# Two-branch transformer block: global attention, windowed attention, MLP and gating

A Trainium2 kernel in raw Bass, and a series of changes to it. Each change is traced through the code, then its result is given.

The kernel normalises 4096 tokens, runs causal global attention with an output projection, then two rounds of windowed local attention and an MLP, and gates the result with SiLU. Each stage is a function that allocates its own on-chip tensors and gives each engine it uses its own instruction stream, ordered against the others by counting semaphores. In local_attention_layer a loop of NI + 4 trips pipelines pairs of 128-token windows: project fills the two BP banks, squares and turn read them, and the normalised queries and keys land in QK. score_max builds window scores in the four banks of SU, row_max takes their maxima on the vector engine, and score_turned rebuilds transposed scores in SU less the maximum, which weights exponentiates. Waits on max_done, exp_done, rope_done, sq_done and similar counters guard every reuse of a bank.

## The inputs

The reference program's inputs, by name, type and shape:

~~~text
L0_attn_x: float32 [1, 4096, 256]
L0_attn_Wq: float32 [256, 256]
L0_attn_bq: float32 [256]
L0_attn_Wk: float32 [256, 256]
L0_attn_bk: float32 [256]
L0_attn_Wv: float32 [256, 256]
L0_attn_bv: float32 [256]
L0_attn_Wo: float32 [256, 256]
L0_attn_bo: float32 [256]
L0_ffn_wqkv: float32 [2, 256, 1536]
L0_ffn_q_scale: float32 [2, 64]
L0_ffn_k_scale: float32 [2, 64]
L0_ffn_wo: float32 [2, 512, 256]
L0_ffn_ln_g: float32 [2, 256]
L0_ffn_ln_b: float32 [2, 256]
L0_ffn_w1: float32 [2, 256, 1364]
L0_ffn_b1: float32 [2, 1364]
L0_ffn_w2: float32 [2, 682, 256]
L0_ffn_b2: float32 [2, 256]
~~~

## The kernel

This version passes the check below. Parts that the changes do not touch are left out, as marked.

~~~python
from contextlib import ExitStack, contextmanager
import concourse.bass as bass
from concourse import mybir
F32 = mybir.dt.float32
BF16 = mybir.dt.bfloat16
F32R = mybir.dt.float32r
ALU = mybir.AluOpType
ACT = mybir.ActivationFunctionType
AX = mybir.AxisListType
P = 128
S = 4096
E = 256
NT = S // P
C = 512
NC = S // C
TPC = C // P
EC = E // P
EPS = 1e-5
MASKED = -1e30
H, D = 16, 16
GH = 4
G = H // GH
DV = D + 1
NPART = 2
KQ = 3 * D
KM = KQ + NPART
ROWS = 64
VW = 32
LH, LD = 8, 64
INNER = LH * LD
DEPTH = 2
HID = E * 4 * 2 // 3
HC = (HID + P - 1) // P
HP = HC * P
# ... lines 35 to 42 left out
def semaphores(nc, prefix=""):
    taken = []
    def sem(name):
        taken.append(nc.alloc_semaphore(prefix + name))
# ... lines 47 to 50 left out
def layer_norm_and_project(nc, ctx0, X, x, w_qkv, b_cols, b_v, cos, sin, ident, k_parts, q_parts, v_aug, ones, nulls):
    with ExitStack() as ctx:
        def sb(name, shape, dt=F32):
            return ctx.enter_context(nc.sbuf_tensor(name, shape, dt))
# ... lines 55 to 75 left out
        ps_t = ctx.enter_context(nc.psum_tensor("pps_t", [P, EC, C], F32))
        ps_p = ctx.enter_context(nc.psum_tensor("pps_p", [P, 2, 2, C], F32))
        ps_v = ctx.enter_context(nc.psum_tensor("pps_v", [P, TPC, E], F32))
# ... lines 79 to 102 left out
        NG = 4
        block = ctx.enter_context(nc.Block())
        @block.sync
        def _(sp):
            for c in range(NC):
                sp.dma_start(X[:, c * TPC:(c + 1) * TPC, :],
                             x[c * C:(c + 1) * C, :].rearrange("(a p) e -> p a e", p=P)).then_inc(x_in[c], 16)
                if c == 0:
                    for dst, src in ((w_sb[:, :, :], w_qkv), (bc_sb[:, :], b_cols), (bv_sb[:, :], b_v),
                                     (id_sb[:, :], ident), (cos_sb[:, :], cos), (sin_sb[:, :], sin)):
                        sp.dma_start(dst, src).then_inc(w_in, 16)
            def chunk(c):
                token, tile = (c * C, c * TPC) if isinstance(c, int) else (sp.snap(c * C), sp.snap(c * TPC))
# ... lines 116 to 137 left out
        def _(pool):
            pool.memset(one[:, :], 1.0).then_inc(one_set, 1)
            pool.memset(none[:, :], 0.0).then_inc(none_set, 1)
            pool.memset(half[:, :], -0.5).then_inc(half_set, 1)
            pool.wait_ge(half_set, 1)
            for c in range(NC):
                pool.wait_ge(aggr_done, c * TPC + TPC)
                pool.tensor_scalar(ve[:, c * TPC:(c + 1) * TPC], mv[:, c * TPC:(c + 1) * TPC, 1], EPS, None, ALU.add).then_inc(pool_ve, 1)
                pool.wait_ge(pool_ve, c + 1)
                pool.tensor_tensor(rstd[:, c * TPC:(c + 1) * TPC], ve[:, c * TPC:(c + 1) * TPC], half[:, :], ALU.pow).then_inc(rstd_done, 1)
            def chunk(c):
                for g in range(NG):
                    n = c * NG + g
                    b = g % 2
                    pool.wait_ge(rope_done, 2 * n + 2)
                    pool.tensor_tensor(rot[:, b, :], ta[:, b, :], tb[:, b, :], ALU.add).then_inc(rot_done, 1)
                    pool.wait_ge(rot_done, n + 1)
                    pool.wait_ge(p1_done, n + 1)
                    pool.tensor_tensor(parts[:, b, 1, :], rot[:, b, :], parts[:, b, 0, :].bitcast(F32), ALU.subtract
                                       ).then_inc(p2_done, 1)
            repeat(pool, NC, chunk)
        @block.scalar
        def _(act):
            def chunk(c):
                act.wait_ge(xn_done, c * TPC + TPC)
                upto(act, t_done, c)
                act.activation(xs[:, :, :], X[:, bass.ds(c * TPC, TPC), :], ACT.Copy).then_inc(xs_done, 1)
                act.wait_ge(t_done, c + 1)
                upto(act, v_done, c)
                act.activation(xT[:, :, :], ps_t[:, :, :], ACT.Copy).then_inc(xT_done, 1)
                for g in range(NG):
                    n = c * NG + g
                    b = g % 2
                    act.wait_ge(rot_done, n + 1)
                    upto(act, parts_out[b], 16 * NPART * (c * 2 + g // 2))
                    act.activation(parts[:, b, 0, :], rot[:, b, :], ACT.Copy).then_inc(p1_done, 1)
            repeat(act, NC, chunk)
        @block.tensor
        def _(pe):
            pe.wait_ge(w_in, 6 * 16)
            def chunk(c):
                pe.wait_ge(xs_done, c + 1)
                upto(pe, xT_done, c)
                for a in range(TPC):
                    for e in range(EC):
                        last = pe.transpose(ps_t[:, e, a * P:(a + 1) * P], xs[:, a, e * P:(e + 1) * P], id_sb[:, :])
                last.then_inc(t_done, 1)
                pe.wait_ge(xT_done, c + 1)
                for g in range(NG):
                    n = c * NG + g
                    upto(pe, rope_done, c * (2 * NG) + max(0, 2 * (g - 1)))
                    col = (g // 2) * 2 * E + (g % 2) * P
                    for s in range(2):
                        for e in range(EC):
                            last = pe.matmul(ps_p[:, g % 2, s, :], w_sb[:, e, col + s * E:col + s * E + P], xT[:, e, :],
                                             start=(e == 0), stop=(e == EC - 1))
                    last.then_inc(p_done, 1)
                upto(pe, vsb_done, c)
                for a in range(TPC):
                    for e in range(EC):
                        last = pe.matmul(ps_v[:, a, :], xT[:, e, a * P:(a + 1) * P], w_sb[:, e, 4 * E:5 * E],
                                         start=(e == 0), stop=(e == EC - 1))
                last.then_inc(v_done, 1)
            repeat(pe, NC, chunk)
        @block.vector
        def _(dve):
            dve.memset(v_sb[:, :, :, D:DV], 1.0).then_inc(ones_set, 1)
            for c in range(NC):
# ... lines 206 to 210 left out
                for a in range(TPC):
                    dve.wait_ge(stat_done, c * TPC + a + 1)
                    dve.bn_aggr(mv[:, c * TPC + a, :], stats[:, a, :]).then_inc(aggr_done, 1)
            dve.wait_ge(aggr_done, NT)
            for c in range(NC):
                dve.wait_ge(rstd_done, c + 1)
# ... lines 217 to 244 left out
def pace(order):
    AHEAD = 3
    PAIRS = GH // 2
# ... lines 248 to 274 left out
def global_attention(nc, k_parts, q_parts, v_aug, o_raw, ident, ones, nulls, identb, mask_k, mask_q):
    with ExitStack() as ctx:
        def sb(name, shape, dt=F32):
            return ctx.enter_context(nc.sbuf_tensor(name, shape, dt))
        sem = ctx.enter_context(semaphores(nc))
        PAIRS = GH // 2
        QR, SR, PR = 3, 3, 3
# ... lines 282 to 295 left out
        slots = [ctx.enter_context(nc.psum_tensor(f"ps_s{i}", [P, 2, C], F32)) for i in range(SR)]
        ps_t = ctx.enter_context(nc.psum_tensor("ps_t", [P, C], F32))
        ps_o = ctx.enter_context(nc.psum_tensor("ps_o", [P, C], F32))
# ... lines 299 to 317 left out
        NB = len(order)
        first, plan = pace(order)
        NSTEP = len(plan)
# ... lines 321 to 353 left out
        def _(sp):
            for dst, src in ((id_f, ident), (id_b, identb), (mk_sb, mask_k), (mq_sb, mask_q)):
                sp.dma_start(dst[:, :], src).then_inc(const_in, 16)
            for i in range(2):
                for x in range(2):
                    sp.dma_start(kst[i][ROWS * x + KQ:ROWS * x + KM, :, :].bitcast(F32),
                                 ones.rearrange("a (p n) -> a p n", p=PAIRS)).then_inc(const_in, 16)
                    sp.dma_start(kst[i][ROWS * x + KM:ROWS * x + ROWS, :, :].bitcast(F32),
                                 nulls[0:ROWS - KM, :].rearrange("a (p n) -> a p n", p=PAIRS)).then_inc(const_in, 16)
            def load_k(g, j):
                cols = slice(j * C, (j + 1) * C)
# ... lines 365 to 408 left out
        def _(pool):
            pool.memset(zero[:, :], 0.0).then_inc(zero_set, 1)
            pool.wait_ge(zero_set, 1)
            for b in range(NB):
                p = b % 2
                pool.wait_ge(negm_done, b + 1)
                if b >= 2:
                    pool.wait_ge(turned, b - 1)
                pool.tensor_tensor(msplit[:, p, :, 0], negm[:, p, :], zero[:, :], ALU.add).then_inc(m1_done, 1)
                pool.wait_ge(m1_done, b + 1)
                pool.tensor_tensor(msplit[:, p, :, 1], negm[:, p, :], msplit[:, p, :, 0].bitcast(F32), ALU.subtract
                                   ).then_inc(split_done, 1)
        @block.scalar
        def _(act):
            def take_sums(b):
                act.wait_ge(pv_done, 2 * last_step[b] + 2)
                if b >= 2:
                    act.wait_ge(o_out[b % 2], 16 * (b // 2))
                act.activation(o_sb[:, b % 2, :], ps_o[:, :], ACT.Copy).then_inc(o_done, 1)
            for s, (b, g, j, i, _, _) in enumerate(plan):
                off = max(0, i - TPC * j) * P
                if s >= PR:
                    act.wait_ge(pv_done, 2 * (s - PR) + 2)
                for hp in range(2):
                    n = 2 * s + hp
                    act.wait_ge(scored, n + 1)
                    act.activation(probs[:, s % PR, 2 * hp:2 * hp + 2, off:C], slots[place["score", n] % SR][:, :, off:C],
                                   ACT.Exp, scale=float(D) ** -0.5).then_inc(exp_done, 1)
                if i == 0 and b > 0:
                    take_sums(b - 1)
            take_sums(NB - 1)
# ... lines 440 to 470 left out
        def _(pe):
            pe.wait_ge(const_in, 12 * 16)
            pe.wait_ge(o_zero, 1)
            seen_k = set()
            seen_q = set()
            def need_k(g, j):
                for jj in range(j + 1):
                    if (g, jj) not in seen_k:
                        seen_k.add((g, jj))
                        pe.wait_ge(k_in[g % 2][jj], 16 * 5 * (g // 2 + 1))
            def free(at):
                if at >= SR:
                    kind, n = filled[at - SR]
                    pe.wait_ge(max_read if kind == "max" else exp_done, n + 1)
            def do(unit):
                b = unit[1]
# ... lines 487 to 564 left out
def project_out(nc, y_rows, o_raw, w_o, b_o, bcast):
    with ExitStack() as ctx:
        def sb(name, shape, dt=F32):
            return ctx.enter_context(nc.sbuf_tensor(name, shape, dt))
# ... lines 569 to 575 left out
        Y = sb("oy", [P, NT, E])
        ps_d = ctx.enter_context(nc.psum_tensor("ops_d", [P, G, C], F32))
        ps_y = ctx.enter_context(nc.psum_tensor("ops_y", [P, TPC, 512], F32))
# ... lines 579 to 588 left out
        def _(sp):
            sp.dma_start(wo_sb[:, :, :], w_o).then_inc(const_in, 16)
            sp.dma_start(bo_sb[:, :], b_o).then_inc(const_in, 16)
            sp.dma_start(sel[:, :], bcast).then_inc(const_in, 16)
            for c in range(NC):
                upto(sp, on_done, c * G)
                sp.dma_start(raw[:, :, :], o_raw[:, c:c + 1, :, :].rearrange("g c p n -> p g (c n)")
                             ).then_inc(raw_in, 16)
                if c >= 1:
                    sp.wait_ge(y_out, c * TPC)
                    sp.dma_start(y_rows[:, (c - 1) * TPC:c * TPC, :], Y[:, (c - 1) * TPC:c * TPC, :]).then_inc(y_stored, 16)
            sp.wait_ge(y_out, NC * TPC)
            sp.dma_start(y_rows[:, NT - TPC:NT, :], Y[:, NT - TPC:NT, :]).then_inc(y_stored, 16)
            sp.wait_ge(y_stored, 16 * NC)
        @block.tensor
        def _(pe):
            pe.wait_ge(const_in, 48)
            def chunk(c):
                pe.wait_ge(raw_in, 16 * c + 16)
                upto(pe, rec_done, c * G)
                for g in range(G):
                    pe.matmul(ps_d[:, g, :], sel[:, :], raw[:, g, :], start=True, stop=True).then_inc(den_done, 1)
                upto(pe, y_out, c * TPC)
                for a in range(TPC):
                    for g in range(G):
                        if a == 0:
                            pe.wait_ge(on_done, c * G + g + 1)
                        last = pe.matmul(ps_y[:, a, 0:E], on[:, g, a * P:(a + 1) * P], wo_sb[:, g, :],
                                         start=(g == 0), stop=(g == G - 1))
                    last.then_inc(y_done, 1)
            repeat(pe, NC, chunk)
        @block.vector
        def _(dve):
            dve.wait_ge(const_in, 48)
            def chunk(c):
                for g in range(G):
                    dve.wait_ge(den_done, c * G + g + 1)
                    dve.reciprocal(rec[:, g, :], ps_d[:, g, :]).then_inc(rec_done, 1)
                upto(dve, y_done, c * TPC)
                for g in range(G):
                    dve.wait_ge(rec_done, c * G + g + 1)
                    dve.tensor_tensor(on[:, g, :], raw[:, g, :], rec[:, g, :], ALU.mult).then_inc(on_done, 1)
                for a in range(TPC):
                    dve.wait_ge(y_done, c * TPC + a + 1)
                    dve.tensor_tensor(Y[:, bass.ds(c * TPC + a, 1), :].rearrange("p a e -> p (a e)"),
                                      ps_y[:, a, 0:E], bo_sb[:, :], ALU.add).then_inc(y_out, 1)
            repeat(dve, NC, chunk)
def product3(pe, out, a_hi, a_lo, b_hi, b_lo, start, stop):
    pe.matmul(out, a_hi, b_hi, start=start, stop=False)
    pe.matmul(out, a_hi, b_lo, start=False, stop=False)
    return pe.matmul(out, a_lo, b_hi, start=False, stop=stop)
def local_attention_layer(nc, layer, X, w_qkv, w_o, rope, scale_cols, ident, identb, window_mask):
    with ExitStack() as ctx:
        def sb(name, shape, dt=F32):
            return ctx.enter_context(nc.sbuf_tensor(f"a{layer}_{name}", shape, dt))
        sem = ctx.enter_context(semaphores(nc, f"a{layer}_"))
        def psum(name, shape):
            return ctx.enter_context(nc.psum_tensor(f"a{layer}_{name}", shape, F32))
        OC = INNER // P
        NI = NT // 2
        N2 = 2 * P
        RW, PR, VR = 6, 4, 10
        HQ = LD // 2
        wq_hi, wq_lo = (sb(f"wq{i}", [P, EC, 3 * INNER], F32R) for i in "hl")
        wo_hi, wo_lo = (sb(f"wo{i}", [P, OC, E], F32R) for i in "hl")
        id_sb = sb("id", [P, P])
        idb_sb = sb("idb", [P, P], BF16)
        mask = sb("mask", [P, 2 * N2], BF16)
        sc_sb = sb("sc", [P, 4])
        nsc = sb("nsc", [P, 4])
        half = sb("half", [P, 2 * 16])
        blocks = sb("blocks", [P, HQ])
        ones = sb("ones", [P, HQ])
        row1 = sb("row1", [P, P], F32R)
        tab = sb("tab", [P, 4, N2])
        hT_hi, hT_lo = (sb(f"hT{i}", [P, 2, EC, N2 + 1], F32R) for i in "hl")
        t = sb("t", [P, 2, 2, 2, N2])
        rot = sb("rot", [P, 4, 2, N2])
# ... lines 667 to 671 left out
        QK = sb("QK", [P, 8, RW * P])
        V = sb("V", [P, VR, INNER])
# ... lines 674 to 676 left out
        PT = sb("PT", [P, PR, 4, 2 * N2])
# ... lines 678 to 681 left out
        SU = psum("SU", [P, 4, 512])
        BP = [psum(f"BP{i}", [P, 2, N2]) for i in range(2)]
# ... lines 684 to 696 left out
        def win(w):
            return 0 <= w < NT
        def last_pair(kb):
            return min((kb + 1) // 2, NI - 1)
        def spans(w, n):
            a = w % RW
            if a + n <= RW:
                return [(a * P, 0, n * P)]
            return [(a * P, 0, (RW - a) * P), (0, (RW - a) * P, (a + n - RW) * P)]
        block = ctx.enter_context(nc.Block())
        @block.sync
        def _(sp):
            sp.dma_start(stage[:, 0:EC * 3 * INNER], w_qkv).then_inc(wq_in, 16)
            for dst, src in ((id_sb[:, :], ident), (idb_sb[:, :], identb), (mask[:, :], window_mask), (sc_sb[:, :], scale_cols)):
                sp.dma_start(dst, src).then_inc(const_in, 16)
            sp.wait_ge(wh_done, 1)
            sp.wait_ge(wl_done, 1)
            sp.dma_start(stage[:, 0:OC * E], w_o).then_inc(wo_in, 16)
            for k in range(NI):
                if k >= 1:
                    sp.wait_ge(rope_done, 16 * k)
                sp.dma_start(tab[:, :, :], rope[:, k, :, :]).then_inc(tab_in, 16)
        @block.gpsimd
        def _(pool):
# ... lines 721 to 724 left out
            for k in range(NI + 4):
# ... lines 726 to 733 left out
                if live(k):
                    for g in range(4):
# ... lines 736 to 739 left out
                        pool.tensor_tensor(rot[:, g, :, :].rearrange("p a b -> p (a b)"),
                                           t[:, n % 2, 0, :, :].rearrange("p a b -> p (a b)"),
                                           t[:, n % 2, 1, :, :].rearrange("p a b -> p (a b)"), ALU.add).then_inc(rot_done, 1)
                    pool.wait_ge(ssc_done, k + 1)
                    if k >= 1:
# ... lines 745 to 748 left out
        def _(act):
# ... lines 750 to 754 left out
            act.wait_ge(set_done, 10)
            def weights(kb):
                for b in range(2):
                    act.wait_ge(s2_done, kb + 1)
                    if b == 0 and kb >= PR:
                        act.wait_ge(av_done, 2 * (last_pair(kb - PR) + 1))
                    w = N2 if kb + 1 < NT else P
                    act.activation(PT[:, kb % PR, 2 * b:2 * b + 2, :].rearrange("p i (q c) -> p i q c", q=2)[:, :, :, 0:w],
                                   SU[:, 2 * b:2 * b + 2, :].rearrange("p i (q c) -> p i q c", q=2)[:, :, :, 0:w],
                                   ACT.Exp).then_inc(exp_done, 1)
            def turn_max(w):
                act.wait_ge(mt_done, w + 1)
                if w >= RW:
                    act.wait_ge(s2_done, w - RW + 1)
                act.activation(negm[:, :, (w % RW) * P:(w % RW + 1) * P], B7[:, 0:N2].rearrange("p (q c) -> p q c", q=2), ACT.Copy
                               ).then_inc(nm_done, 1)
# ... lines 771 to 775 left out
            def squares(n):
                act.wait_ge(p_done, n + 1)
                if n >= 4:
                    act.wait_ge(ss_done, n // 4)
                act.activation(sq[:, n % 4, :, :], BP[n % 2][:, :, :], ACT.Square).then_inc(sq_done, 1)
            for k in range(NI + 4):
                p = k - 4
# ... lines 783 to 819 left out
                if live(k):
                    act.wait_ge(ss_done, k + 1)
                    if k >= 1:
                        act.wait_ge(sst_done, k)
                    act.activation(sse[:, :], B6[:, 0:N2], ACT.Copy).then_inc(sse_done, 1)
                if win(2 * k - 2):
                    turn_max(2 * k - 2)
        @block.tensor
        def _(pe):
            pe.wait_ge(const_in, 64)
            pe.wait_ge(wh_done, 2)
            pe.wait_ge(wl_done, 2)
            pe.wait_ge(set_done, 10)
            def mask_unit():
                for i in range(4):
                    pe.matmul(SU[:, i, :], idb_sb[:, :], mask[:, :], start=True, stop=False, skip_group_check=True)
            def score_max(w):
                if w >= 1:
                    pe.wait_ge(max_done, 2 * w)
                if w >= 3:
                    pe.wait_ge(exp_done, 2 * (w - 2))
                mask_unit()
                a = (w % RW) * P
                for q in range(2):
                    pe.wait_ge(nrm_done, 2 * (w // 2) + q + 1)
                    for d in range(2):
                        for at, off, n in (spans(w - 1, 2) if w else [(0, P, P)]):
                            for i in range(4):
                                rows = slice(32 * i, 32 * i + 32)
                                last = pe.matmul(SU[:, i, q * N2 + off:q * N2 + off + n], QK[rows, 4 * q + d, a:a + P],
                                                 QK[rows, 4 * q + 2 + d, at:at + n], start=False, stop=(d == 1),
                                                 tile_position=(32 * i, 0), skip_group_check=True)
                last.then_inc(s1_done, 1)
            def score_turned(kb):
                pe.wait_ge(max_done, 2 * min(kb + 3, NT))
                if kb >= 1:
                    pe.wait_ge(exp_done, 2 * kb)
                pe.wait_ge(nm_done, min(kb + 2, NT))
                mask_unit()
                a = (kb % RW) * P
                runs = spans(kb, 2 if kb + 1 < NT else 1)
                for q in range(2):
                    for at, off, n in runs:
                        for i in range(4):
                            rows = slice(32 * i, 32 * i + 32)
                            pe.matmul(SU[:, i, q * N2 + off:q * N2 + off + n], row1[rows, :], negm[rows, q, at:at + n],
                                      start=False, stop=False, tile_position=(32 * i, 0), skip_group_check=True)
                for q in range(2):
                    for d in range(2):
                        for at, off, n in runs:
                            for i in range(4):
                                rows = slice(32 * i, 32 * i + 32)
                                last = pe.matmul(SU[:, i, q * N2 + off:q * N2 + off + n], QK[rows, 4 * q + 2 + d, a:a + P],
                                                 QK[rows, 4 * q + d, at:at + n], start=False, stop=(d == 1),
                                                 tile_position=(32 * i, 0), skip_group_check=True)
                last.then_inc(s2_done, 1)
            def turn_max(w):
                pe.wait_ge(ml_done, w + 1)
                if w >= 1:
                    pe.wait_ge(nm_done, w)
                k = (w + 3) // 2
                if live(k):
                    pe.wait_ge(hh_done, 2 * (k + 1))
                    pe.wait_ge(hl_done, 2 * (k + 1))
                for q in range(2):
                    last = pe.transpose(B7[:, q * P:(q + 1) * P],
                                        msp[:, w % 2, q, :, :].rearrange("p a b -> p (a b)").bitcast(F32), id_sb[:, :])
                last.then_inc(mt_done, 1)
            def project(k, g):
                n = 4 * k + g
                if g < 2:
                    if k >= 1:
                        pe.wait_ge(nrm_done, 2 * (k - 1) + g + 1)
                else:
                    pe.wait_ge(rope_done, 4 * (n - 1))
                pe.wait_ge(hh_done, 2 * (k + 1))
                pe.wait_ge(hl_done, 2 * (k + 1))
                for d in range(2):
                    col = (g % 2) * INNER + (g // 2) * N2 + d * P
                    for e in range(EC):
                        tok = slice(1 - e, 1 - e + N2)
                        last = product3(pe, BP[g % 2][:, d, :], wq_hi[:, e, col:col + P], wq_lo[:, e, col:col + P],
                                        hT_hi[:, k % 2, e, tok], hT_lo[:, k % 2, e, tok], e == 0, e == EC - 1)
                last.then_inc(p_done, 1)
            def values(n):
# ... lines 905 to 914 left out
                for e in range(EC):
                    lo = 1 - e + (n % 2) * P
                    last = product3(pe, B6[:, :], hT_hi[:, k % 2, e, lo:lo + P], hT_lo[:, k % 2, e, lo:lo + P],
                                    wq_hi[:, e, 2 * INNER:3 * INNER], wq_lo[:, e, 2 * INNER:3 * INNER], e == 0, e == EC - 1)
                last.then_inc(v_done, 1)
            def weigh(p, q):
                k = p + 3
                n = 4 * min(k, NI - 1) + 2 + q
                pe.wait_ge(rope_done, 4 * (n + 1))
                if k >= NI:
                    pe.wait_ge(nrm_done, 2 * NI)
                    pe.wait_ge(on_done, 2 * (p - 1) + q + 1)
                if q == 0:
                    pe.wait_ge(exp_done, 2 * (2 * p + 2))
                    pe.wait_ge(vc_done, 2 * p + 2)
                    pe.wait_ge(nm_done, min(2 * k - 1, NT))
                elif live(k):
                    pe.wait_ge(ssc_done, k + 1)
                else:
                    pe.wait_ge(x2_done, k - 3)
                sums = (B7, B6)[q]
# ... lines 936 to 947 left out
            for k in range(NI + 4):
                if win(2 * k - 3):
                    score_max(2 * k - 3)
                if live(k):
                    if k >= 4:
                        pe.wait_ge(rec_done, 2 * (k - 4) + 1)
                    if k >= 2:
                        pe.wait_ge(nm_done, min(2 * k - 3, NT))
                    for e in range(EC):
                        for a in range(2):
                            last = pe.transpose(B7[:, e * N2 + a * P:e * N2 + (a + 1) * P],
                                                X[:, 2 * k + a, e * P:(e + 1) * P], id_sb[:, :])
                    last.then_inc(xt_done, 1)
                if live(k - 1):
                    c = k - 1
                    pe.wait_ge(rnx_done, c + 1)
                    for b in range(2):
                        if k >= 4:
                            pe.wait_ge(on_done, 2 * (k - 4) + b + 1)
                        else:
                            pe.wait_ge(rope_done, 4 * (4 * c + 2 + b + 1))
                        for g in range(2):
                            for a in range(2):
                                last = pe.transpose(BP[b][:, g, a * P:(a + 1) * P],
                                                    rnx[:, 4 * a + 2 * b + g, :, :].rearrange("p h o -> p (h o)"), id_sb[:, :])
                        last.then_inc(bc_done, 1)
                if live(k - 4):
                    p = k - 4
                    pe.wait_ge(olo_done, p + 1)
                    for a in range(2):
                        tok = slice(a * P, (a + 1) * P)
# ... lines 979 to 998 left out
                if live(k):
                    pe.wait_ge(sq_done, 4 * k + 4)
                    pe.wait_ge(vc_done, 2 * k + 2)
                    for d in range(2):
# ... lines 1003 to 1017 left out
        def _(dve):
            dve.memset(blocks[:, :], 0.0).then_inc(clear_done, 1)
            dve.memset(row1[:, :].bitcast(F32), 0.0).then_inc(clear_done, 1)
            dve.wait_ge(clear_done, 2)
            for i in range(4):
                dve.memset(blocks[32 * i:32 * i + 32, i:i + 1], 1.0).then_inc(set_done, 1)
                dve.memset(row1[32 * i:32 * i + 2, :].bitcast(F32), 1.0).then_inc(set_done, 1)
            dve.wait_ge(wh_done, 1)
            dve.tensor_tensor(wq_lo[:, :, :].rearrange("p a b -> p (a b)"), stage[:, 0:EC * 3 * INNER],
                              wq_hi[:, :, :].rearrange("p a b -> p (a b)").bitcast(F32), ALU.subtract).then_inc(wl_done, 1)
            dve.wait_ge(const_in, 64)
            dve.tensor_scalar(nsc[:, :], sc_sb[:, :], -1.0, None, ALU.mult).then_inc(nsc_done, 1)
            dve.wait_ge(wh_done, 2)
            dve.tensor_tensor(wo_lo[:, :, :].rearrange("p a b -> p (a b)"), stage[:, 0:OC * E],
                              wo_hi[:, :, :].rearrange("p a b -> p (a b)").bitcast(F32), ALU.subtract).then_inc(wl_done, 1)
            dve.wait_ge(nsc_done, 1)
            dve.wait_ge(set_done, 10)
            def row_max(w):
                dve.wait_ge(s1_done, w + 1)
                if w >= 2:
                    dve.wait_ge(ml_done, w - 1)
                lo = 0 if w else P
                for b in range(2):
                    dve.tensor_reduce(mx[:, w % 2, 2 * b:2 * b + 2, :],
                                      SU[:, 2 * b:2 * b + 2, :].rearrange("p i (q c) -> p i q c", q=2)[:, :, :, lo:N2],
                                      AX.X, ALU.max).then_inc(max_done, 1)
                dve.wait_ge(max_done, 2 * (w + 1))
                if w >= 2:
                    dve.wait_ge(mt_done, w - 1)
                hi = msp[:, w % 2, :, :, 0].rearrange("p q i -> p i q")
                lo = msp[:, w % 2, :, :, 1].rearrange("p q i -> p i q")
                dve.tensor_scalar(hi, mx[:, w % 2, :, :], -1.0, None, ALU.mult).then_inc(mh_done, 1)
                dve.wait_ge(mh_done, w + 1)
                dve.scalar_tensor_tensor(out=lo, in0=mx[:, w % 2, :, :], scalar=-1.0, in1=hi.bitcast(F32),
                                         op0=ALU.mult, op1=ALU.subtract).then_inc(ml_done, 1)
            def turn(k, g):
                n = 4 * k + g
                dve.wait_ge(sq_done, n + 1)
                if g == 0:
                    dve.wait_ge(tab_in, 16 * (k + 1))
# ... lines 1058 to 1068 left out
            for k in range(NI + 4):
# ... lines 1070 to 1094 left out
                if live(k - 4):
                    p = k - 4
                    dve.wait_ge(wo_done, p + 1)
                    xt = X[:, 2 * p:2 * p + 2, :].rearrange("p a e -> p (a e)")
                    dve.tensor_tensor(xt, B6[:, :], xt, ALU.add).then_inc(x2_done, 1)
                if live(k):
                    turn(k, 0)
# ... lines 1102 to 1104 left out
                if live(k):
# ... lines 1106 to 1110 left out
                    dve.tensor_scalar(ssc[:, :, :, :], B6[:, 0:N2].rearrange("p (a g c) -> p a g c", a=2, g=4)[:, :, :, 0:4],
                                      1e-24, None, ALU.max).then_inc(ssc_done, 1)
                if live(k - 3):
                    p = k - 3
# ... lines 1115 to 1123 left out
def mlp_layer(nc, layer, X, w_1, w_2, b_1, ln_cols, b_2, ident, shift, carry):
    with ExitStack() as ctx:
        def sb(name, shape, dt=F32):
            return ctx.enter_context(nc.sbuf_tensor(f"m{layer}_{name}", shape, dt))
        sem = ctx.enter_context(semaphores(nc, f"m{layer}_"))
        def psum(name, shape):
            return ctx.enter_context(nc.psum_tensor(f"m{layer}_{name}", shape, F32))
# ... lines 1131 to 1154 left out
        UR = 3
# ... lines 1156 to 1169 left out
        def tile(k, a):
            return X[:, bass.ds(k * TPC + a, 1), :]
        block = ctx.enter_context(nc.Block())
        @block.sync
        def _(sp):
            sp.dma_start(stage[:, :], w_1).then_inc(w1_in, 16)
            for dst, src in ((b1_sb, b_1), (ln_sb, ln_cols), (b2_sb, b_2), (id_sb, ident), (sh_sb, shift), (ca_sb, carry)):
                sp.dma_start(dst[:, :], src).then_inc(const_in, 16)
            sp.wait_ge(wh_done, 1)
            sp.wait_ge(wl_done, 1)
            sp.dma_start(stage[:, 0:HC * E], w_2).then_inc(w2_in, 16)
        @block.gpsimd
        def _(pool):
            pool.memset(half[:, :], -0.5).then_inc(half_set, 1)
            pool.wait_ge(half_set, 1)
            def slot(k):
                if live(k):
                    pool.wait_ge(ve_done, k + 1)
                    upto(pool, hn_done, 2 * TPC * k)
                    pool.tensor_tensor(rstd[:, :], ve[:, :], half[:, :], ALU.pow).then_inc(rs_done, 1)
                if live(k - 1):
                    c = k - 1
                    for m in range(HC):
                        pool.wait_ge(uh_done, c * HC + m + 1)
                        if m == 0:
                            upto(pool, y_done, c)
                        pool.tensor_tensor(u_lo[:, m, :], uf[:, m % 2, :], u_hi[:, m, :].bitcast(F32), ALU.subtract
                                           ).then_inc(ul_done, 1)
            slots(pool, slot)
        @block.scalar
        def _(act):
            act.wait_ge(w1_in, 16)
            act.activation(w1_hi[:, :, :].rearrange("p a b -> p (a b)"), stage[:, :], ACT.Copy).then_inc(wh_done, 1)
            act.wait_ge(w2_in, 16)
            act.activation(w2_hi[:, :, :].rearrange("p a b -> p (a b)"), stage[:, 0:HC * E], ACT.Copy).then_inc(wh_done, 1)
            act.wait_ge(const_in, 6 * 16)
            def slot(k):
                if live(k - 1):
                    c = k - 1
                    for m in range(HC):
                        act.wait_ge(um_done, 2 * (c * HC + m) + 1)
                        if m >= 2:
                            act.wait_ge(uf_done, c * HC + m - 1)
                        else:
                            upto(act, uf_done, c * HC)
                        act.activation(gl[:, m % 2, :], bank_u[(2 * m) % UR][:, :], ACT.Gelu,
                                       bias=b1_sb[:, HC + m:HC + m + 1]).then_inc(gl_done, 1)
                if live(k):
                    for e in range(EC):
                        act.wait_ge(th_done, k * EC + e + 1)
                        upto(act, hlo_done, k * EC)
                        act.activation(hf[:, e, :], bank_t[:, e, :], ACT.Identity, scale=ln_sb[:, e:e + 1],
                                       bias=ln_sb[:, EC + e:EC + e + 1]).then_inc(hf_done, 1)
            slots(act, slot)
        @block.tensor
        def _(pe):
            pe.wait_ge(const_in, 6 * 16)
            pe.wait_ge(wh_done, 2)
            pe.wait_ge(wl_done, 2)
            def slot(k):
# ... lines 1230 to 1238 left out
                if live(c):
                    pe.wait_ge(hlo_done, c * EC + EC)
                    pe.wait_ge(hhi_done, c * EC + EC)
                    for m in range(HC):
                        for side in range(2):
                            n = 2 * m + side
                            if n >= UR:
                                mm, ss = (n - UR) // 2, (n - UR) % 2
                                pe.wait_ge(uf_done if ss else gl_done, c * HC + mm + 1)
                            elif n == 0:
                                upto(pe, uf_done, c * HC)
# ... lines 1250 to 1275 left out
        def _(dve):
            for i, (hi, lo, s, n) in enumerate(((w1_hi, w1_lo, w1_in, EC * 2 * HP), (w2_hi, w2_lo, w2_in, HC * E))):
                dve.wait_ge(wh_done, i + 1)
                dve.tensor_tensor(lo[:, :, :].rearrange("p a b -> p (a b)"), stage[:, 0:n],
                                  hi[:, :, :].rearrange("p a b -> p (a b)").bitcast(F32), ALU.subtract).then_inc(wl_done, 1)
            dve.wait_ge(const_in, 6 * 16)
            def slot(k):
                c = k - 1
                if live(k):
# ... lines 1285 to 1293 left out
                    dve.wait_ge(ag_done, TPC * (k + 1))
                    dve.tensor_scalar(ve[:, :], mv[:, :, 1], EPS, None, ALU.add).then_inc(ve_done, 1)
                    dve.wait_ge(rs_done, k + 1)
                    upto(dve, th_done, k * EC)
# ... lines 1298 to 1340 left out
def gate(nc, X, y_rows, x, out):
    with ExitStack() as ctx:
        x0 = ctx.enter_context(nc.sbuf_tensor("f_x0", [P, NT, E], F32))
        sg = ctx.enter_context(nc.sbuf_tensor("f_sg", [P, NT, E], F32))
        pr = ctx.enter_context(nc.sbuf_tensor("f_pr", [P, NT, E], F32))
        Y = ctx.enter_context(nc.sbuf_tensor("f_y", [P, NT, E], F32))
# ... lines 1347 to 1351 left out
        def part(t, c):
            return t[:, c * TPC:(c + 1) * TPC, :]
        def rows(d, c):
            return d[c * C:(c + 1) * C, :].rearrange("(a p) e -> p a e", p=P)
        @block.sync
        def _(sp):
            for c in range(NC):
                sp.dma_start(part(Y, c), part(y_rows, c)).then_inc(y_in[c], 16)
                sp.dma_start(part(x0, c), rows(x, c)).then_inc(x_in[c], 16)
            for c in range(NC):
                sp.wait_ge(sum_done, c + 1)
                sp.dma_start(rows(out, c), part(pr, c)).then_inc(stored, 16)
            sp.wait_ge(stored, 16 * NC)
        @block.scalar
        def _(act):
            for c in range(NC):
                act.activation(part(sg, c), part(X, c), ACT.Silu).then_inc(silu_done, 1)
        @block.vector
        def _(dve):
            for c in range(NC):
                dve.wait_ge(silu_done, c + 1)
                dve.wait_ge(y_in[c], 16)
                dve.tensor_tensor(part(sg, c), part(Y, c), part(sg, c), ALU.mult).then_inc(prod_done, 1)
                dve.wait_ge(prod_done, c + 1)
                dve.wait_ge(x_in[c], 16)
                dve.tensor_tensor(part(pr, c), part(sg, c), part(x0, c), ALU.add).then_inc(sum_done, 1)
def build(nc, t, out, stop=99):
    X = nc.alloc_sbuf_tensor("X", [P, NT, E], F32)
    y_rows = nc.dram_tensor("y_rows", [P, NT, E], F32).ap()
    k_parts = nc.dram_tensor("k_parts", [H, NPART, D, S], F32).ap()
    q_parts = nc.dram_tensor("q_parts", [H, NPART, D, S], F32).ap()
    ones = nc.dram_tensor("ones_rows", [2, 2 * S], F32).ap()
    nulls = nc.dram_tensor("null_rows", [16, 2 * S], F32).ap()
    v_aug = nc.dram_tensor("v_aug", [G, P, NT, GH * VW], F32).ap()
    o_raw = nc.dram_tensor("o_raw", [G, NC, P, C], F32).ap()
    layer_norm_and_project(nc, None, X, t["x"], t["w_qkv"], t["b_cols"], t["b_v"], t["cos"], t["sin"], t["ident"],
                           k_parts, q_parts, v_aug, ones, nulls)
    global_attention(nc, k_parts, q_parts, v_aug, o_raw, t["ident"], ones, nulls,
                     *(t[n].bitcast(BF16) for n in ("identb", "mask_k", "mask_q")))
    project_out(nc, y_rows, o_raw, t["w_o"], t["b_o"], t["bcast"])
    for layer in range(DEPTH):
        n = str(layer)
        local_attention_layer(nc, layer, X, t["w_lqkv" + n], t["w_lo" + n], t["rope"], t["rope_scale" + n], t["ident"],
                              t["identb"].bitcast(BF16), t["window_mask"].bitcast(BF16))
        mlp_layer(nc, layer, X, t["w_1" + n], t["w_2" + n], t["b_1" + n], t["ln" + n], t["b_2" + n], t["ident"],
                  t["shift"], t["carry"])
    gate(nc, X, y_rows, t["x"], out)
def lay_out(inp):
    import numpy as np
    f = {k: np.asarray(v) for k, v in inp.items()}
    arr = {}
    def bf16_bits(w):
        return (w.astype(np.float32).view(np.uint32) >> 16).astype(np.uint16)
    def rows(w):
        return np.ascontiguousarray(w.reshape(-1, P, w.shape[1]).transpose(1, 0, 2))
    pair = np.arange(E).reshape(-1, 2)[:, ::-1].reshape(-1)
# ... lines 1408 to 1417 left out
    arr["cos"] = np.ascontiguousarray(np.tile(cos.T, (P // D, 1)).astype(np.float32))
    arr["sin"] = np.ascontiguousarray(np.tile(sin.T, (P // D, 1)).astype(np.float32))
# ... lines 1420 to 1431 left out
    for l in range(DEPTH):
# ... lines 1433 to 1439 left out
        arr["rope_scale" + n] = np.ascontiguousarray(np.tile(np.concatenate([qs.reshape(2, -1), ks.reshape(2, -1)]).T, (4, 1)))
# ... lines 1441 to 1450 left out
        arr["b_2" + n] = np.ascontiguousarray(np.broadcast_to(f["L0_ffn_b2"][l], (P, E)))
    hd = np.arange(0, LD, 2, dtype=np.float32)
    freq = (np.arange(S, dtype=np.float32)[:, None] * (1.0 / np.float32(10000.0) ** (hd / LD)).astype(np.float32)[None, :])
    freq = freq.astype(np.float64)
    base = (hd.astype(np.float64) + 0.4 * LD) / (1.4 * LD)
    grow = base[None, :] ** ((np.arange(S)[:, None] - S // 2) / (P / 2.0))
    table = np.stack([8.0 * np.cos(freq) * grow, 8.0 * np.sin(freq) * grow, np.cos(freq) / grow, np.sin(freq) / grow])
    table = table.reshape(4, NT // 2, 2 * P, LD // 2).transpose(3, 1, 0, 2).astype(np.float32)
    arr["rope"] = np.ascontiguousarray(np.tile(table, (4, 1, 1, 1)))
    both = np.concatenate([np.where(c < r, MASKED, 0.0), np.where(c > r, MASKED, 0.0)], 1)
    arr["window_mask"] = bf16_bits(np.tile(both, (1, 2)))
    arr["shift"] = (c == r + 1).astype(np.float32)
    arr["carry"] = ((r == P - 1) & (c == 0)).astype(np.float32)
    arr["bcast"] = (r == 32 * (c // 32) + D).astype(np.float32)
    return arr
def kernel(**inputs):
    import concourse.bacc as bacc
    from concourse.bass_utils import run_bass_kernel_spmd
    arrays = lay_out(inputs)
    nc = bacc.Bacc("TRN2", target_bir_lowering=False, num_devices=1)
    t = {n: nc.dram_tensor("in_" + n, a.shape, mybir.dt.from_np(a.dtype), kind="ExternalInput").ap()
         for n, a in arrays.items()}
    out = nc.dram_tensor("out", (S, E), F32, kind="ExternalOutput").ap()
# ... lines 1474 to 1477 left out
~~~

## The check

Each version is built for the chip and then run in the instruction-level simulator with its race detector on. The run must end, and the outputs must be finite and agree with the reference within bounds. A version can fail by a data race (a PSUM bank conflict among them), a semaphore race, a deadlock, NaN or inf, wrong values, a read of memory that it has not written, or a refusal by the build. The simulator fills memory that was never written with NaN and refuses most reads of bytes that still belong to an earlier tile.

## Change 1, to the kernel above

~~~diff
--- before.py
+++ after.py
@@ -637,7 +637,7 @@
     pe.matmul(out, a_hi, b_hi, start=start, stop=False)
     pe.matmul(out, a_hi, b_lo, start=False, stop=False)
     return pe.matmul(out, a_lo, b_hi, start=False, stop=stop)
-def local_attention_layer(nc, layer, X, w_qkv, w_o, rope, scale_cols, ident, identb, window_mask):
+def local_attention_layer(nc, layer, X, w_qkv, w_o, rope, scale_cols, ident, identb, window_mask, window_mask_f):
     with ExitStack() as ctx:
         def sb(name, shape, dt=F32):
             return ctx.enter_context(nc.sbuf_tensor(f"a{layer}_{name}", shape, dt))
@@ -654,6 +654,8 @@
         id_sb = sb("id", [P, P])
         idb_sb = sb("idb", [P, P], BF16)
         mask = sb("mask", [P, 2 * N2], BF16)
+        mask_f = sb("maskf", [P, N2])
+        idle = sb("idle", [P, 1])
         sc_sb = sb("sc", [P, 4])
         nsc = sb("nsc", [P, 4])
         half = sb("half", [P, 2 * 16])
@@ -707,7 +709,8 @@
         @block.sync
         def _(sp):
             sp.dma_start(stage[:, 0:EC * 3 * INNER], w_qkv).then_inc(wq_in, 16)
-            for dst, src in ((id_sb[:, :], ident), (idb_sb[:, :], identb), (mask[:, :], window_mask), (sc_sb[:, :], scale_cols)):
+            for dst, src in ((id_sb[:, :], ident), (idb_sb[:, :], identb), (mask[:, :], window_mask), (sc_sb[:, :], scale_cols),
+                             (mask_f[:, :], window_mask_f)):
                 sp.dma_start(dst, src).then_inc(const_in, 16)
             sp.wait_ge(wh_done, 1)
             sp.wait_ge(wl_done, 1)
@@ -826,7 +829,7 @@
                     turn_max(2 * k - 2)
         @block.tensor
         def _(pe):
-            pe.wait_ge(const_in, 64)
+            pe.wait_ge(const_in, 80)
             pe.wait_ge(wh_done, 2)
             pe.wait_ge(wl_done, 2)
             pe.wait_ge(set_done, 10)
@@ -835,23 +838,22 @@
                     pe.matmul(SU[:, i, :], idb_sb[:, :], mask[:, :], start=True, stop=False, skip_group_check=True)
             def score_max(w):
                 if w >= 1:
-                    pe.wait_ge(max_done, 2 * w)
+                    pe.wait_ge(max_done, 8 * w)
                 if w >= 3:
                     pe.wait_ge(exp_done, 2 * (w - 2))
-                mask_unit()
                 a = (w % RW) * P
                 for q in range(2):
                     pe.wait_ge(nrm_done, 2 * (w // 2) + q + 1)
                     for d in range(2):
-                        for at, off, n in (spans(w - 1, 2) if w else [(0, P, P)]):
+                        for s, (at, off, n) in enumerate(spans(w - 1, 2) if w else [(0, P, P)]):
                             for i in range(4):
                                 rows = slice(32 * i, 32 * i + 32)
                                 last = pe.matmul(SU[:, i, q * N2 + off:q * N2 + off + n], QK[rows, 4 * q + d, a:a + P],
-                                                 QK[rows, 4 * q + 2 + d, at:at + n], start=False, stop=(d == 1),
+                                                 QK[rows, 4 * q + 2 + d, at:at + n], start=(q == 0 and d == 0 and s == 0), stop=(d == 1),
                                                  tile_position=(32 * i, 0), skip_group_check=True)
                 last.then_inc(s1_done, 1)
             def score_turned(kb):
-                pe.wait_ge(max_done, 2 * min(kb + 3, NT))
+                pe.wait_ge(max_done, 8 * min(kb + 3, NT))
                 if kb >= 1:
                     pe.wait_ge(exp_done, 2 * kb)
                 pe.wait_ge(nm_done, min(kb + 2, NT))
@@ -1025,7 +1027,7 @@
             dve.wait_ge(wh_done, 1)
             dve.tensor_tensor(wq_lo[:, :, :].rearrange("p a b -> p (a b)"), stage[:, 0:EC * 3 * INNER],
                               wq_hi[:, :, :].rearrange("p a b -> p (a b)").bitcast(F32), ALU.subtract).then_inc(wl_done, 1)
-            dve.wait_ge(const_in, 64)
+            dve.wait_ge(const_in, 80)
             dve.tensor_scalar(nsc[:, :], sc_sb[:, :], -1.0, None, ALU.mult).then_inc(nsc_done, 1)
             dve.wait_ge(wh_done, 2)
             dve.tensor_tensor(wo_lo[:, :, :].rearrange("p a b -> p (a b)"), stage[:, 0:OC * E],
@@ -1037,11 +1039,12 @@
                 if w >= 2:
                     dve.wait_ge(ml_done, w - 1)
                 lo = 0 if w else P
-                for b in range(2):
-                    dve.tensor_reduce(mx[:, w % 2, 2 * b:2 * b + 2, :],
-                                      SU[:, 2 * b:2 * b + 2, :].rearrange("p i (q c) -> p i q c", q=2)[:, :, :, lo:N2],
-                                      AX.X, ALU.max).then_inc(max_done, 1)
-                dve.wait_ge(max_done, 2 * (w + 1))
+                dve.memset(idle[:, :], 0.0)
+                for i in range(4):
+                    for q in range(2):
+                        dve.tensor_tensor_reduce(SU[:, i, q * N2 + lo:(q + 1) * N2], SU[:, i, q * N2 + lo:(q + 1) * N2], mask_f[:, lo:N2], 1.0, -3.0e38,
+                                                 ALU.add, ALU.max, mx[:, w % 2, i, q:q + 1]).then_inc(max_done, 1)
+                dve.wait_ge(max_done, 8 * (w + 1))
                 if w >= 2:
                     dve.wait_ge(mt_done, w - 1)
                 hi = msp[:, w % 2, :, :, 0].rearrange("p q i -> p i q")
@@ -1392,7 +1395,7 @@
     for layer in range(DEPTH):
         n = str(layer)
         local_attention_layer(nc, layer, X, t["w_lqkv" + n], t["w_lo" + n], t["rope"], t["rope_scale" + n], t["ident"],
-                              t["identb"].bitcast(BF16), t["window_mask"].bitcast(BF16))
+                              t["identb"].bitcast(BF16), t["window_mask"].bitcast(BF16), t["window_mask_f"])
         mlp_layer(nc, layer, X, t["w_1" + n], t["w_2" + n], t["b_1" + n], t["ln" + n], t["b_2" + n], t["ident"],
                   t["shift"], t["carry"])
     gate(nc, X, y_rows, t["x"], out)
@@ -1458,6 +1461,7 @@
     table = table.reshape(4, NT // 2, 2 * P, LD // 2).transpose(3, 1, 0, 2).astype(np.float32)
     arr["rope"] = np.ascontiguousarray(np.tile(table, (4, 1, 1, 1)))
     both = np.concatenate([np.where(c < r, MASKED, 0.0), np.where(c > r, MASKED, 0.0)], 1)
+    arr["window_mask_f"] = np.ascontiguousarray(both.astype(np.float32))
     arr["window_mask"] = bf16_bits(np.tile(both, (1, 2)))
     arr["shift"] = (c == r + 1).astype(np.float32)
     arr["carry"] = ((r == P - 1) & (c == 0)).astype(np.float32)
~~~

The change drops mask_unit from score_max, gives the first score matmuls start=True, and has row_max add mask_f and take each maximum in eight tensor_tensor_reduce instructions that write back to SU. Two things are to be checked: whether every SU column that row_max reads holds only the current window's scores, and whether every wait on max_done counts eight increments per window.

SU is `[P, 4, 512]` in F32, so index i names one bank. `start=(q == 0 and d == 0 and s == 0)` holds for the first matmul into each bank. The Trainium skill's page "PSUM — Partial Sum Buffer" states that such a matmul clears the written bits of the whole bank on the quadrants it writes, and 128 output rows cover all four. Later pieces with d == 0 therefore overwrite and those with d == 1 add. For w >= 1 the spans cover columns 0 to 255 of each half. For w == 0 they cover 128 to 255, and lo = P makes row_max read only those.

row_max now issues 4 × 2 = 8 increments per window. The printed waits ask `8 * w`, `8 * min(kb + 3, NT)` and `8 * (w + 1)`, so each still means whole windows. The eight write-backs touch disjoint slices of SU.

mask_f arrives by the fifth DMA on const_in: 5 × 16 = 80, and both printed waits ask 80. The memset of idle precedes the closing wait on max_done, which orders it before the next window's.

Verdict: it passes the check.

Result: the version passed the check.

## Change 2, to the kernel above

~~~diff
--- before.py
+++ after.py
@@ -921,6 +921,7 @@
                 k = p + 3
                 n = 4 * min(k, NI - 1) + 2 + q
                 pe.wait_ge(rope_done, 4 * (n + 1))
+                pe.wait_ge(sq_done, n + 1)
                 if k >= NI:
                     pe.wait_ge(nrm_done, 2 * NI)
                     pe.wait_ge(on_done, 2 * (p - 1) + q + 1)
@@ -966,6 +967,7 @@
                             pe.wait_ge(on_done, 2 * (k - 4) + b + 1)
                         else:
                             pe.wait_ge(rope_done, 4 * (4 * c + 2 + b + 1))
+                            pe.wait_ge(sq_done, 4 * c + 2 + b + 1)
                         for g in range(2):
                             for a in range(2):
                                 last = pe.transpose(BP[b][:, g, a * P:(a + 1) * P],
~~~

The change adds a wait on sq_done to weigh and another to the rnx transposes into BP, each next to an existing wait on rope_done. Two things are to be checked: whether squares can bring sq_done to n + 1 before weigh needs it, and whether squares can reach 4 * c + 2 + b + 1 without work that the tensor engine issues after the transposes.

weigh takes `n = 4 * min(k, NI - 1) + 2 + q`, at most 4 * NI - 1 = 63, and squares(n) raises sq_done to n + 1, at most 64. The line above the new wait asks rope_done for `4 * (n + 1)`. That counter is worth four per turn: sync waits for `16 * k` before it refills tab, which serves four turns. turn(k, g) opens with `dve.wait_ge(sq_done, n + 1)`, so rope_done reaches that count only after sq_done has reached n + 1. The new wait asks for nothing that the old one did not already need.

Before the rnx transposes c is k - 1, and the counts are 4 * c + 3 for b = 0 and 4 * c + 4 for b = 1. One trip earlier, when k equalled c, the tensor engine passed `pe.wait_ge(sq_done, 4 * k + 4)`, which is 4 * c + 4. The semaphore only rises, so both counts stand before the transposes are reached, and no later tensor-engine work is needed. Neither new wait can stall the loop.

Verdict: it passes the check.

Result: the version passed the check.

## Change 3, on top of change 2

~~~diff
--- before.py
+++ after.py
@@ -921,7 +921,6 @@
                 k = p + 3
                 n = 4 * min(k, NI - 1) + 2 + q
                 pe.wait_ge(rope_done, 4 * (n + 1))
-                pe.wait_ge(sq_done, n + 1)
                 if k >= NI:
                     pe.wait_ge(nrm_done, 2 * NI)
                     pe.wait_ge(on_done, 2 * (p - 1) + q + 1)
~~~

The change removes the wait on sq_done from weigh and keeps the one before the rnx transposes. Two things are to be checked: whether the wait on rope_done in weigh also orders the read of BP by squares(n) before what weigh writes, and whether the clamped n names the last projection into that bank when k >= NI.

squares(n) reads `BP[n % 2]` on the scalar engine and raises sq_done to n + 1 when that activation completes. turn(k, g) opens with `dve.wait_ge(sq_done, n + 1)`, so the vector engine's work for turn n starts after that read. rope_done is worth four per turn, as sync's `16 * k` for four turns shows. When weigh passes `pe.wait_ge(rope_done, 4 * (n + 1))`, turn n has finished, and through its first line so has squares(n). The chain runs from scalar to vector to tensor engine, and every link is a semaphore.

NT is 32 and NI is 16. For k >= NI the clamp gives n = 4 * 15 + 2 + q, that is 62 or 63. project(15, 2 + q) is that projection, and it writes `BP[g % 2]`, which is BP[q]. No trip with a larger k projects, so it is the last one into that bank. The tensor engine also passed `pe.wait_ge(sq_done, 4 * k + 4)` at k = 15, which asks 64. After that trip, `pe.wait_ge(nrm_done, 2 * NI)` covers the final broadcasts. No read of BP by squares is left open.

Verdict: it passes the check.

Result: the version passed the check.

## Change 4, on top of change 2

~~~diff
--- before.py
+++ after.py
@@ -967,7 +967,6 @@
                             pe.wait_ge(on_done, 2 * (k - 4) + b + 1)
                         else:
                             pe.wait_ge(rope_done, 4 * (4 * c + 2 + b + 1))
-                            pe.wait_ge(sq_done, 4 * c + 2 + b + 1)
                         for g in range(2):
                             for a in range(2):
                                 last = pe.transpose(BP[b][:, g, a * P:(a + 1) * P],
~~~

The change removes the wait on sq_done before the rnx transposes into BP and keeps the one in weigh. Two things are to be checked: whether rope_done at 4 * (4 * c + 2 + b + 1) implies that squares has finished reading BP[b], and whether on_done gives BP[b] the same protection when k >= 4.

For b = 0 or 1 the threshold `4 * (4 * c + 2 + b + 1)` is four increments for each turn up to number 4 * c + 2 + b, the projection with g = 2 + b into BP[b]. That turn begins with `dve.wait_ge(sq_done, n + 1)`, so its increments follow the completion of squares on the same bank. The tensor engine has a second, direct order: in trip c it passed `pe.wait_ge(sq_done, 4 * k + 4)`, which is 4 * c + 4 and covers both values of b.

For k >= 4 the branch waits for `2 * (k - 4) + b + 1` on on_done, the count that belongs to weigh(k - 4, b). That call has p + 3 = c, so its n is 4 * c + 2 + b, and it waits for rope_done at 4 * (n + 1) and for sq_done at n + 1 before it uses its bank. The direct wait of trip c also stands ahead of this branch, because it does not depend on k >= 4. Each transpose into BP[b] therefore comes after the scalar engine's read of that bank.

Verdict: it passes the check.

Result: the version passed the check.

## Change 5, on top of change 1

~~~diff
--- before.py
+++ after.py
@@ -655,6 +655,7 @@
         idb_sb = sb("idb", [P, P], BF16)
         mask = sb("mask", [P, 2 * N2], BF16)
         mask_f = sb("maskf", [P, N2])
+        junk = sb("junk", [P, N2], BF16)
         idle = sb("idle", [P, 1])
         sc_sb = sb("sc", [P, 4])
         nsc = sb("nsc", [P, 4])
@@ -1042,7 +1043,7 @@
                 dve.memset(idle[:, :], 0.0)
                 for i in range(4):
                     for q in range(2):
-                        dve.tensor_tensor_reduce(SU[:, i, q * N2 + lo:(q + 1) * N2], SU[:, i, q * N2 + lo:(q + 1) * N2], mask_f[:, lo:N2], 1.0, -3.0e38,
+                        dve.tensor_tensor_reduce(junk[:, lo:N2], SU[:, i, q * N2 + lo:(q + 1) * N2], mask_f[:, lo:N2], 1.0, -3.0e38,
                                                  ALU.add, ALU.max, mx[:, w % 2, i, q:q + 1]).then_inc(max_done, 1)
                 dve.wait_ge(max_done, 8 * (w + 1))
                 if w >= 2:
~~~

The change sends the elementwise output of each tensor_tensor_reduce in row_max to a new BF16 buffer junk instead of back to SU. Two things are to be checked: whether successive writes of junk are ordered with no wait between them, and whether the maximum put in mx suits the exponent that score_turned later forms.

row_max issues eight tensor_tensor_reduce instructions per window, four values of i by two of q, and all eight name the same output, `junk[:, lo:N2]`. Each carries `.then_inc(max_done, 1)`, but the vector engine's only wait on that count, `dve.wait_ge(max_done, 8 * (w + 1))`, stands after the loops. In row_max(0), lo is P, so the instruction with i = 0, q = 0 writes columns 128 to 255 of junk. The one with i = 0, q = 1 follows it and writes the same columns with no wait between them. In the version it starts from, each instruction wrote its own slice of SU.

The maximum is still taken over SU plus mask_f, and each result goes to its own column of mx. score_turned rebuilds SU through mask_unit with `start=True`, so it needs no write-back. That place holds.

The Trainium skill's page "VectorE: DVE Perf Modes" says that the pipeline flush between instructions is not a data-visibility fence, and the race detector likewise accepts no bare program order here. Nothing reads junk, so a chip's results would not be harmed. The version fails by a data race between the first two writes of junk.

Verdict: it fails with a data race.

Result: the version failed with a data race.

~~~text
RaceCondition: Single-core race (core 0)
WRITE(a0_junk) without proper synchronization with prior op WRITE(a0_junk) which is DVE instruction #1584, but this WRITE is only synchronized with DVE instructions through #1574.
Prior Instruction I-27124 : DVE TENSOR_TENSOR_REDUCE_ADD_MAX out=[dt.bfloat16@a0_junk_set+128:[[256, 128], [1, 128]], dt.float32@a0_mx_set:[[16, 128], [1, 1]]] in=[dt.float32@a0_SU_set+128:[[2048, 128], [1, 128]], dt.float32@a0_maskf_set+128:[[256, 128], [1, 128]], -300000000000000000000000000000000000000, 1] isa_opcode=174 verify=True op_name=TENSOR_TENSOR_REDUCE_ADD_MAX rd1_en=True subdim=0 shape=CustomDveShape.TTSS imm2=0.0 row=1 perf_max=0 stateful=False 
[cut]
~~~

## Change 6, to the kernel above

~~~diff
--- before.py
+++ after.py
@@ -892,6 +892,7 @@
                         pe.wait_ge(nrm_done, 2 * (k - 1) + g + 1)
                 else:
                     pe.wait_ge(rope_done, 4 * (n - 1))
+                    pe.wait_ge(sq_done, n - 1)
                 pe.wait_ge(hh_done, 2 * (k + 1))
                 pe.wait_ge(hl_done, 2 * (k + 1))
                 for d in range(2):
~~~

The change adds a wait for sq_done to reach n - 1 in project, on the branch where g is 2 or 3. Two things are to be checked: whether n - 1 is the count at which squares has finished with the previous contents of BP[g % 2], and whether squares can reach it without work that the tensor engine issues later.

project takes `n = 4 * k + g` and writes `BP[g % 2]`. For g of 2 or 3 the projection that filled this bank before it in the trip is number n - 2, with g - 2 of the same parity. squares(n - 2) reads `BP[n % 2]`, the same bank, and its increment brings sq_done from n - 2 to n - 1. The count n - 1 is therefore exactly the end of that read.

squares(n - 2) waits for p_done at n - 1, which project(k, g - 2) supplies ahead of this call. From n - 2 = 4 on it also waits for ss_done at `n // 4` of its own number: 4 * k and 4 * k + 1 both give k, the total of trips 0 to k - 1. Neither needs a matmul that comes after the new wait. The line above asks rope_done for `4 * (n - 1)`, four per turn through number n - 2, and that turn opens with `dve.wait_ge(sq_done, n + 1)` for its own n, which is n - 1 here. The count therefore already stands when rope_done lets the tensor engine through, and the added wait returns at once.

Verdict: it passes the check.

Result: the version passed the check.

## Change 7, to the kernel above

~~~diff
--- before.py
+++ after.py
@@ -835,10 +835,9 @@
                     pe.matmul(SU[:, i, :], idb_sb[:, :], mask[:, :], start=True, stop=False, skip_group_check=True)
             def score_max(w):
                 if w >= 1:
-                    pe.wait_ge(max_done, 2 * w)
+                    pe.wait_ge(max_done, 8 * w)
                 if w >= 3:
                     pe.wait_ge(exp_done, 2 * (w - 2))
-                mask_unit()
                 a = (w % RW) * P
                 for q in range(2):
                     pe.wait_ge(nrm_done, 2 * (w // 2) + q + 1)
~~~

The change raises score_max's wait on max_done from 2 * w to 8 * w and removes its call of mask_unit. Two things are to be checked: whether row_max increments max_done often enough to reach 8 * w before score_max(w) must proceed, and whether SU starts each window with the mask and accumulation state that the start=False score matmuls need.

row_max issues two reductions per window, one for each b, so row_max(0) brings max_done to 2. score_max(1) now asks for 8, and row_max(1) cannot add more until score_max(1) has raised s1_done. That wait can never be met, but it stands under `if w >= 1` and score_max(0) runs before it.

mask_unit was the only `start=True` writer of SU ahead of the scores. Without it, score_max(0) passes its nrm_done waits and issues matmuls into SU with `start=False`. score_turned also calls mask_unit, but it first needs maxima of three windows, so nothing of this layer has written SU. project_out filled all eight banks, four with ps_d and four with ps_y, and the four banks of SU lie where ps_d was.

The Trainium skill's page "PSUM — Partial Sum Buffer" states that a matmul without the first flag adds wherever the written bit is set. ps_d was written over all 512 columns, so the first score matmul adds to old denominators. The simulator refuses this read of bytes that belong to ops_d. On a chip the scores would be wrong and unmasked.

Verdict: it reads memory that it has not written, or goes out of bounds.

Result: the version read memory that it had not written, or went out of bounds.

~~~text
RuntimeError: Attempt to read data for psum tensor a0_SU (id: 11) accessed memory that's potentially conflicting with
  - ops_d (line 577, 
~~~
